# A change to a kernel

A Trainium2 kernel in raw Bass. Each change is traced through the code before it is run; then its result is given, and at the end why.

## The inputs

From the reference program:

~~~python
kernel_name = 'mk_conv_seq_d2_conv_nchw384_r4_aada41'
~~~

The reference program's inputs, by name, type and shape:

~~~text
x: float32 [32, 96, 32, 32]
L0_conv_key_v_input_reduction: float32 [32, 96, 32, 32]
L0_conv_wq: float32 [256, 96]
L0_conv_sq: float32 [256]
L0_conv_bq: float32 [256]
L0_conv_wkv: float32 [32, 96]
L0_conv_skv: float32 [32]
L0_conv_bkv: float32 [32]
L0_conv_wp: float32 [96, 256]
L0_conv_sp: float32 [96]
L0_conv_bp: float32 [96]
L0_conv_w1: float32 [384, 96]
L0_conv_s1: float32 [384]
L0_conv_b1: float32 [384]
L0_conv_wdw: float32 [384, 1, 3, 3]
L0_conv_bdw: float32 [384]
L0_conv_w2: float32 [96, 384]
L0_conv_s2: float32 [96]
L0_conv_b2: float32 [96]
L1_conv_g1: float32 [96]
L1_conv_b1: float32 [96]
L1_conv_Wc: float32 [96, 16, 3, 3]
L1_conv_g2: float32 [96]
L1_conv_b2: float32 [96]
L1_conv_w_fc1: float32 [96, 384]
L1_conv_b_fc1: float32 [384]
L1_conv_w_fc2: float32 [384, 96]
L1_conv_b_fc2: float32 [96]
~~~

## The kernel

This version passes the check below. Parts that the changes do not touch are left out, as marked.

~~~python
import numpy as np
from contextlib import ExitStack
import concourse.bass as bass
from concourse import mybir
F32, F16, BF16 = mybir.dt.float32, mybir.dt.float16, mybir.dt.bfloat16
ALU, ACT, AX = mybir.AluOpType, mybir.ActivationFunctionType, mybir.AxisListType
NIMG, CH, HW = 32, 96, 32
GROUPS, GC = 6, 16
PX, PY = 4, 2
AR, AC = HW // PY, HW // PX
BR, BC = AR + 1, AC + 1
CHUNK = 4
A_COLS, B_COLS = CHUNK * AR * AC, CHUNK * BR * BC
ITERS = 25
EPS = 1e-6
H_SCALE, W_SCALE, NU_SCALE = 2.0 ** 14, 2.0 ** 8, 2.0 ** -4
# ... lines 17 to 22 stand in the diff
        sb = lambda n, s, d=F32: ctx.enter_context(nc.sbuf_tensor("nn_" + n, s, d))
        sem = lambda n: ctx.enter_context(nc.semaphore("nn_" + n))
        wsum = sb("wsum", [128, GROUPS]); wrec = sb("wrec", [128, GROUPS])
        w1 = sb("w1", [128, 2, 2, 2, GROUPS, 128], F16)
        w2 = sb("w2", [128, 2, 2, 2, GROUPS, 128], F16)
        ident = sb("ident", [128, 128], F16)
        blk = sb("blk", [128, 8, GC])
        hf = [sb(f"hf{u}", [128, GROUPS, A_COLS]) for u in (0, 1)]
        wz1 = sb("wz1", [128, 3, GROUPS, 128], F16)
        wz2 = sb("wz2", [128, 3, GROUPS, 128], F16)
        hh = [sb(f"hh{u}", [128, GROUPS, CHUNK, BR, AC], F16) for u in (0, 1)]
        z1 = [sb(f"z1{u}", [128, GROUPS, A_COLS], F16) for u in (0, 1)]
        z2 = [sb(f"z2{u}", [128, GROUPS, CHUNK, BR, AC], F16) for u in (0, 1)]
        zn = sb("zn", [128, 2, GROUPS, CHUNK, BR, BC], F16)
        zn1, zn2 = zn[:, 0], zn[:, 1]
        hl = [sb(f"hl{u}", [128, GROUPS, A_COLS], F16) for u in (0, 1)]
        xs = [sb(f"xs{u}", [128, GROUPS, CHUNK, NB_B]) for u in (0, 1)]
        nh_flat = sb("nh", [128, GROUPS * B_COLS], F16)
        nl_flat = sb("nl", [128, GROUPS * B_COLS], F16)
        nh, nl = (t[:, :].rearrange("p (g i r c) -> p g i r c", g=GROUPS, i=CHUNK, r=BR) for t in (nh_flat, nl_flat))
        taps = lambda t: t.rearrange("p (g c s x) -> p g c s x", g=GROUPS, c=GC, s=4)
# ... lines 44 to 52 stand in the diff
        P1 = [ctx.enter_context(nc.psum_tensor(f"nn_P1{i}", [128, 2, 512], F32)) for i in range(2)]
        P2 = [ctx.enter_context(nc.psum_tensor(f"nn_P2{i}", [128, 512], F32)) for i in range(3)]
        PS = ctx.enter_context(nc.psum_tensor("nn_PS", [128, 512], F32))
        w_loaded, zeroed, w_step = map(sem, ("w_loaded", "zeroed", "w_step"))
        w_placed, w_turned, w_copied, mask_step, id_done, blk_done = map(sem, ("w_placed", "w_turned", "w_copied", "mask_step", "id_done", "blk_done"))
        w_packed = sem("w_packed")
        x_loaded = [sem(f"x_loaded{u}") for u in (0, 1)]
# ... lines 60 to 74 stand in the diff
        hi16 = np.float16(H_SCALE / CH)
        hi, lo = (float(np.array([v, v], np.float16).view(np.float32)[0]) for v in (hi16, H_SCALE / CH - float(hi16)))
        start_hh = lambda e, c: e.memset(hh[c][:, :, :, 0:AR].bitcast(F32), hi)
        start_hl = lambda e, c: e.memset(hl[c][:, :, :].bitcast(F32), lo)
        def start_z1(e, c):
            e.memset(z1[c][0:64, :, :].bitcast(F32), hi)
            return e.memset(z1[c][64:128, :, :].bitcast(F32), lo)
        def start_z2(e, c):
            e.memset(z2[c][0:64, :, :, 1:BR].bitcast(F32), hi)
            return e.memset(z2[c][64:128, :, :, 0:AR].bitcast(F32), hi)
# ... lines 85 to 94 left out
        def _(sp):
            sp.wait_ge(zeroed, 1)
            for g in range(GROUPS):
                sp.dma_start(wraw[0:16, g, :, 0:3, :], Wc[16 * g:16 * g + 16]).then_inc(w_loaded, 16)
            sp.wait_ge(w_loaded, 16 * GROUPS)
# ... lines 100 to 105 left out
            def pack_nu_hi(e, q, s):
                e.wait_ge(nu_hi[q], 2 * s + 2)
                e.dma_start(zn[64:128, :, 2 * q:2 * q + 2].rearrange("p z g i r c -> p z (g i r c)"),
                            nh[64:128, 2 * q:2 * q + 2].rearrange("p g i r c -> p (g i r c)").unsqueeze(1).broadcast_to((64, 2, 2 * B_COLS))).then_inc(nu_packed[q], 16)
                e.dma_start(flat(zn2, q)[0:64, :, 0:B_COLS - BC], flat(nh, q)[64:128, :, BC:B_COLS]).then_inc(nu_packed[q], 16)
# ... lines 111 to 143 stand in the diff
            def store_h(e, u, j):
# ... lines 145 to 163 stand in the diff
            with sp.Fori(0, PAIRS - 1) as j:
                pair(sp, j, True)
            pair(sp, PAIRS - 1, False)
            for u in (0, 1):
                sp.wait_ge(h_stored[u], 16 * GROUPS * PAIRS)
            for q in range(3):
                sp.wait_ge(h_packed[0][q], 64 * ITERS * PAIRS)
        @block.gpsimd
        def _(pool):
# ... lines 173 to 176 left out
            pool.memset(blk[:, :, :], 1.0 / H_SCALE).then_inc(mask_step, 1)
# ... lines 178 to 183 left out
            def add(e, c, g, d):
                e.wait_ge(h_raw, 6 * d + g + 1)
# ... lines 186 to 220 stand in the diff
                    e.wait_ge(h_stored[u], 96 * j + 96)
            def first(e, j):
                e.wait_ge(zeroed, 4)
                for c in (0, 1):
                    start_hh(e, c)
                    start_hl(e, c).then_inc(h_init_pool, 1)
                for c in (0, 1):
                    start = e.memset(hf[c][:, :, :], H_SCALE / CH)
                start.then_inc(h_init_pool, 1)
                for u in (0, 1):
                    e.wait_ge(x_loaded[u], 96 * j + 96)
            schedule(pool, first, slot, last)
        @block.scalar
# ... lines 234 to 296 stand in the diff
        @block.vector
# ... lines 298 to 305 stand in the diff
            dve.wait_ge(w_loaded, 16 * (GROUPS + PX * PY - 1))
            wf = wraw[:, :, :, :, :].rearrange("p g c s x -> p g (c s x)")
            fl = wraw[:, :, :, :, :].rearrange("p g c s x -> p (g c s x)")
            dve.scalar_tensor_tensor(fl, fl, -1.0, fl, ALU.mult, ALU.max).then_inc(w_step, 1)
            dve.wait_ge(w_step, 1)
            dve.tensor_reduce(wsum[:, :], wf, AX.X, ALU.add).then_inc(w_step, 1)
            dve.wait_ge(w_step, 2)
            dve.tensor_scalar(wsum[:, :], wsum[:, :], EPS, 1.0 / W_SCALE, ALU.max, ALU.mult).then_inc(w_step, 1)
# ... lines 314 to 316 left out
            for g in range(GROUPS):
                dve.tensor_scalar(wf[:, g, :], wf[:, g, :], wrec[:, g:g + 1], None, ALU.mult).then_inc(w_step, 1)
            dve.wait_ge(w_step, 4 + GROUPS)
            fh, fo = (t[:, :, :, :, :].rearrange("p g c s x -> p (g c s x)") for t in (whi, wlo))
            dve.tensor_copy(fh, fl).then_inc(w_step, 1)
            dve.wait_ge(w_step, 5 + GROUPS)
            dve.tensor_tensor(fo, fl, fh, ALU.subtract).then_inc(w_step, 1)
# ... lines 324 to 345 left out
                dve.tensor_copy(z[0:64, 2, :, :], w[near, 1, 0, 1, :, :]).then_inc(w_packed, 1)
                dve.tensor_copy(z[64:128, 2, :, :], w[near, 1, 1, 1, :, :]).then_inc(w_packed, 1)
# ... lines 348 to 434 stand in the diff
                for c in (0, 1):
# ... lines 436 to 450 stand in the diff
        @block.tensor
        def _(pe):
# ... lines 453 to 474 left out
            def reconstruct_near(u, k, out):
# ... lines 476 to 481 left out
                mm.then_inc(recon, 1)
            def correlate(k):
                for a in (0, 1):
                    for wp, dp in PASSES:
                        pe.matmul(P2[k % 3][:, :], w2[:, wp, a, 0, k, :], (nh, nl)[dp][:, k, :, 1 - a:1 - a + AR, 1:BC],
                                  start=(a, wp, dp) == (0, 0, 0), stop=False)
            def correlate_near(k):
                for a in (0, 1):
                    pe.matmul(P2[k % 3][:, :], wz2[:, a, k, :], zn1[:, k, :, 1 - a:1 - a + AR, 0:AC], start=False, stop=False)
                pe.matmul(P2[k % 3][:, :], wz2[:, 2, k, :], zn2[:, k, :, 0:AR, 0:AC], start=False, stop=True).then_inc(ratio, 1)
# ... lines 492 to 535 stand in the diff
MQ, HID = HEADS * KD, 4 * CH
PIX = HW * HW
HALF = PIX // 2
TAPS = 9
def attention_block(nc, x_in, wq, sq, bq, wkv, skv, bkv, wp, sp_, bp, w1, s1, b1, wdw, bdw, w2, s2, b2, g1, be1, x2_dram, xn_dram):
    ctx = ExitStack()
    with ctx:
        sb = lambda n, s, d=F32: ctx.enter_context(nc.sbuf_tensor("at_" + n, s, d))
# ... lines 544 to 550 left out
        s_xb = ctx.enter_context(nc.semaphore("at_xb"))
# ... lines 552 to 578 left out
        s_nd = ctx.enter_context(nc.semaphore("at_nd"))
        s_nl = ctx.enter_context(nc.semaphore("at_nl"))
# ... lines 581 to 602 left out
        s_xm = ctx.enter_context(nc.semaphore("at_xm"))
        s_xsum = ctx.enter_context(nc.semaphore("at_xsum"))
        s_nt = ctx.enter_context(nc.semaphore("at_nt"))
        s_nr = ctx.enter_context(nc.semaphore("at_nr"))
# ... lines 607 to 648 left out
        xm = [sb(f"xm{i}", [CH, HALF]) for i in (0, 1)]
        nd = sb("nd", [CH, HALF]); nl = sb("nl", [CH, HALF]); ny = sb("ny", [CH, HALF]); nt = sb("nt", [CH, HALF]); nr = sb("nr", [CH, HALF])
        xb = [sb(f"xb{p}", [CH, PX, PY, BR, BC]) for p in (0, 1)]
# ... lines 652 to 722 left out
        def _(e):
# ... lines 724 to 734 left out
            def step(e, i, p, t, conv, att, before):
                o = 1 - p; a = i + 1; ta = t + p
                first = isinstance(i, int) and i < 0
# ... lines 738 to 768 left out
                if att:
                    for h in (0, 1):
# ... lines 771 to 774 left out
                        e.tensor_tensor(inner(xp[o][1]), x1[o][:, HALF * h:HALF * h + HALF].rearrange("p (r c) -> p r c", c=HW),
                                        inner(xp[o][0]), ALU.subtract).then_inc(s_x1_lo, 1)
            images(e, step, lambda e: None)
        @block.scalar
        def _(e):
            e.preload_act_table_set("natural_log_exp_and_others")
            e.wait_ge(s_start, 1)
            def step(e, i, p, t, conv, att, before):
                o = 1 - p; a = i + 1; ta = t + p
                first = isinstance(i, int) and i < 0
                def relu(h, m):
                    u = 3 * h + m
                    e.wait_ge(s_conv, 6 * i + u + 1)
# ... lines 788 to 794 stand in the diff
                    if n == 1:
                        e.wait_ge(s_var, H + 1)
                        e.activation(vl[:, :], PL[0][0:CH, :], ACT.Ln, bias=eps_c[:, :]).then_inc(s_vl, 1)
# ... lines 798 to 805 stand in the diff
                    e.wait_ge(s_q, 4 * a + v + 1)
                    if not first or v >= 2:
                        e.wait_ge(s_e_lo, 4 * a + v - 1)
                    e.activation(e32[v % 2][:, :], PB[:, v % 2, :], ACT.Exp).then_inc(s_e32, 1)
                    e.wait_ge(s_e32, 4 * a + v + 1)
                    if not first:
                        e.wait_ge(s_at, 4 * a + v - 3)
                    e.activation(e16[0][:, v, :], e32[v % 2][:, :], ACT.Copy).then_inc(s_e_hi, 1)
                def s_inv(v):
# ... lines 815 to 817 left out
                    e.activation(sl[:, :], PA[:, 0, :], ACT.Ln).then_inc(s_s_l, 1)
# ... lines 819 to 821 left out
                    e.activation(sy[v % 2][:, :], sl[:, :], ACT.Exp, scale=-1.0).then_inc(s_s_y, 1)
                def a_hi(v):
# ... lines 824 to 826 left out
                    e.activation(a16[0][:, v, :], a32[v % 2][:, :], ACT.Copy).then_inc(s_a_hi, 1)
                H = 2 * i if conv else None
                if att:
# ... lines 830 to 832 left out
                    e.activation(x16[0][:, :], x32[o][:, :], ACT.Copy).then_inc(s_x_hi, 1)
                if conv: relu(0, 0)
                if att:
                    e.wait_ge(s_kcopy, a + 1)
                    if not first:
                        e.wait_ge(s_kt_psum, a)
                    e.activation(kk[0:32, :], PA[0:32, :, :].rearrange("p a b -> p (a b)"), ACT.Exp, bias=nkmax[:, :], accum_out=ksum[:, :]).then_inc(s_kexp, 1)
                    for r in (0, 1):
# ... lines 841 to 847 stand in the diff
                if conv: relu(0, 2)
# ... lines 849 to 855 stand in the diff
                if conv: relu(1, 2); norm(H, 1)
                if att:
                    a_hi(3)
                    for h in (0, 1):
                        e.wait_ge(s_x1, 2 * a + h + 1)
                        if not first and not (isinstance(i, int) and i < 1):
                            e.wait_ge(s_conv, 6 * (a - 1))
                        e.activation(xp[o][0][0:CH, 1 + 16 * h:17 + 16 * h, 1:HW + 1],
# ... lines 864 to 870 stand in the diff
                    if n == 1:
                        e.wait_ge(s_var, H + 1)
                        e.activation(vl[:, :], PL[0][0:CH, :], ACT.Ln, bias=eps_c[:, :]).then_inc(s_vl, 1)
# ... lines 874 to 890 stand in the diff
                last = e.memset(bd[h][:, :], 0.0)
            e.memset(mean_w[:, :], 1.0 / CH); e.memset(sum_w[:, :], 1.0 / X_SCALE)
# ... lines 893 to 897 left out
            for t_, c in [(wq_r[:, m, 0:CH], sq_c[:, m:m + 1]) for m in (0, 1)] + [(wkv_r[:, 0:CH], skv_c[:, :])] + \
                    [(w1_r[:, m, 0:CH], s1_c[:, m:m + 1]) for m in range(3)] + [(wp_r[:, :], sp_c[:, :]), (w2_r[:, :], s2_c[:, :])]:
                e.tensor_scalar(t_, t_, c, None, ALU.mult).then_inc(s_w_scaled, 1)
            e.wait_ge(s_w_scaled, 8)
            for q, (src, rows, k, hi, lo) in enumerate(turns):
                def tap(z):
# ... lines 904 to 906 left out
                    e.tensor_scalar(stage[z % 4][:, :], w1_r[:, m, :], wdw_c[:, m, t:t + 1], None, ALU.mult).then_inc(s_tap, 1)
# ... lines 908 to 918 left out
            def x2_make(H, o_or_p, h):
                e.wait_ge(s_mlp, H + 1)
                e.scalar_tensor_tensor(x2[h][:, :], PL[0][0:CH, :], b2_c[:, :], x1[o_or_p][:, HALF * h:HALF * h + HALF], ALU.add, ALU.add).then_inc(s_x2, 1)
            def norm_scale(H):
                e.wait_ge(s_vy, H + 1)
                e.scalar_tensor_tensor(va[:, :], PL[0][0:CH, :], 1e-6, vy[:, :], ALU.add, ALU.mult).then_inc(s_va, 1)
                e.wait_ge(s_va, H + 1)
                e.tensor_tensor(vb[:, :], va[:, :], vy[:, :], ALU.mult).then_inc(s_vb, 1)
                e.wait_ge(s_vb, H + 1)
                e.scalar_tensor_tensor(vr[:, :], vb[:, :], 3.0, vy[:, :], ALU.subtract, ALU.mult).then_inc(s_vr, 1)
                e.wait_ge(s_vr, H + 1)
                e.scalar_tensor_tensor(va[:, :], PL[1][0:CH, :], -0.5, vr[:, :], ALU.mult, ALU.mult).then_inc(s_xnorm, 1)
                e.wait_ge(s_xnorm, H + 1)
                e.tensor_scalar(vb[:, :], va[:, :], g1_c[:, :], be1_c[:, :], ALU.mult, ALU.add).then_inc(s_xaff, 1)
                e.wait_ge(s_xaff, H + 1)
            def norm_floor(H, h):
                e.tensor_scalar(xm[h][:, :], vb[:, :], EPS, None, ALU.max).then_inc(s_xm, 1)
            def sum_clamp(H):
                e.wait_ge(s_xsum, H + 1)
# ... lines 938 to 947 stand in the diff
                    for lo, xs_ in ((True, slice(0, 3)), (False, slice(3, 4))):
                        if lo:
                            w = lambda t_: v(t_).rearrange("c r (k x) -> c x r k", x=4)[:, 1:4]
                            out = xb[p][:, 0:3, y, r0:r0 + 8, 1:9]
# ... lines 952 to 958 stand in the diff
                def hidden_hi(h, m):
                    u = 3 * h + m
                    e.wait_ge(s_hd, 6 * i + u + 1)
                    if before:
                        e.wait_ge(s_mlp, 2 * i + h - 1)
                    e.tensor_copy(hd16[0][:, u, :], hd32[u % 2][:, :]).then_inc(s_hd_hi, 1)
                def q_max(r):
                    e.wait_ge(s_qt, 2 * a + r + 1)
                    if not first:
                        e.wait_ge(s_q_spread, 2 * a)
                    e.tensor_reduce(qm[:, 4 * r:4 * r + 4, :].rearrange("p t h -> p (t h)"), PBf.rearrange("p (g k) -> p g k", k=KD), AX.X, ALU.max).then_inc(s_q_max, 1)
                def s_newton(v):
                    e.wait_ge(s_s_y, 4 * a + v + 1)
                    e.tensor_tensor(st[:, :], PA[:, 0, :], sy[v % 2][:, :], ALU.mult).then_inc(s_s_t, 1)
                    e.wait_ge(s_s_t, 4 * a + v + 1)
                    e.scalar_tensor_tensor(sr[:, :], st[:, :], 2.0, sy[v % 2][:, :], ALU.subtract, ALU.mult, reverse0=True).then_inc(s_s_r, 1)
# ... lines 975 to 1048 left out
        def _(e):
# ... lines 1050 to 1073 left out
            def step(e, i, p, t, conv, att, before):
                o = 1 - p; a = i + 1
                first = isinstance(i, int) and i < 0
# ... lines 1077 to 1164 left out
def token_mlp(nc, x2_dram, h_dram, g2, be2, wf1, bf1, wf2, bf2, out):
    ctx = ExitStack()
    with ctx:
        sb = lambda n, s, d=F32: ctx.enter_context(nc.sbuf_tensor("ml_" + n, s, d))
# ... lines 1169 to 1227 left out
        def _(e):
# ... lines 1229 to 1241 left out
            def norm(b, p, early):
                if not (isinstance(b, int) and b == B - 1):
                    load(b + 1, 1 - p, isinstance(b, int) and b == 0)
# ... lines 1245 to 1254 left out
        def _(e):
# ... lines 1256 to 1258 left out
            def norm(b, p, early):
                for u in range(UNITS):
                    e.wait_ge(s_yn_hi, UNITS * b + u + 1)
                    if not early:
                        e.wait_ge(s_fc1, 3 * (UNITS * (b - 2) + u) + 3)
                    e.tensor_tensor(y16[1][:, p, u, :], yn[u % 2][:, :], y16[0][:, p, u, :], ALU.subtract).then_inc(s_yn_lo, 1)
# ... lines 1265 to 1274 left out
        def _(e):
            e.wait_ge(s_ready, 1)
            def norm(b, p, early):
# ... lines 1278 to 1324 left out
        def _(e):
# ... lines 1326 to 1340 left out
            def norm(b, p, early):
                for v in (0, 1):
                    i = 2 * p + v
                    e.wait_ge(s_hn, 4 * b + 2 * v + 2)
                    e.wait_ge(s_x_loaded[i], 8 * (b - p) + 16)
                    if not early:
                        e.wait_ge(s_out, UNITS * (b - 2) + 2 * v + 2)
                    e.tensor_tensor(yt[i][:, :], hn[v][:, :], xt[i][:, :], ALU.add).then_inc(s_y, 1)
                for u in range(UNITS):
                    n = UNITS * b + u
                    e.wait_ge(s_vy, n + 1)
                    e.scalar_tensor_tensor(va[:, :], PV[u % 2][0:CH, :], 1e-5, vy[u % 2][:, :], ALU.add, ALU.mult).then_inc(s_va, 1)
                    e.wait_ge(s_va, n + 1)
                    e.tensor_tensor(vb[:, :], va[:, :], vy[u % 2][:, :], ALU.mult).then_inc(s_vb, 1)
                    e.wait_ge(s_vb, n + 1)
                    e.scalar_tensor_tensor(vr[:, :], vb[:, :], 3.0, vy[u % 2][:, :], ALU.subtract, ALU.mult).then_inc(s_vr, 1)
                    e.wait_ge(s_vr, n + 1)
                    if not (isinstance(b, int) and b == 0 and u < 2):
                        e.wait_ge(s_yn_lo, n - 1)
                    e.scalar_tensor_tensor(yn[u % 2][:, :], PX_[u % 2][0:CH, :], -0.5, vr[:, :], ALU.mult, ALU.mult).then_inc(s_yn, 1)
                    e.wait_ge(s_yn, n + 1)
# ... lines 1362 to 1379 left out
        def _(e):
# ... lines 1381 to 1386 left out
            def norm(b, p, early):
                def variance(u):
                    n = UNITS * b + u
                    e.wait_ge(s_sqr, n + 1)
                    if not (isinstance(b, int) and b == 0 and u < 2):
                        e.wait_ge(s_va, n - 1)
                    e.matmul(PV[u % 2][0:CH, :], mean_w[:, :], sqr[u % 2][:, :], start=True, stop=True).then_inc(s_var, 1)
                for u in range(UNITS):
                    n = UNITS * b + u
                    if u % 2 == 0:
                        e.wait_ge(s_y, 2 * b + u // 2 + 1)
                    if not (isinstance(b, int) and b == 0 and u < 2):
                        e.wait_ge(s_yn, n - 1)
                    e.matmul(PX_[u % 2][0:CH, :], centre[:, :], yt[2 * p + u // 2][:, HALF * (u % 2):HALF * (u % 2) + HALF], start=True, stop=True).then_inc(s_centred, 1)
                    if u % 2 == 1:
                        variance(u - 1); variance(u)
# ... lines 1403 to 1445 left out
~~~

## The check

Each version is built for the chip and then run in the instruction-level simulator with its race detector on. The run must end, and the outputs must be finite and agree with the reference within bounds. A version can fail by a data race, a semaphore race, a deadlock, NaN or inf, wrong values, a read of memory that it has not written, or a refusal by the build. The simulator fills memory that was never written with NaN and refuses most reads of bytes that still belong to an earlier tile. The race detector takes semaphore waits and drains, with what follows from them, as order. Queue order serves between TensorE's matmuls and transposes, except in the row-tile case below; on another engine it does not order a compute instruction's write after an earlier compute instruction's read, whatever the distance. It also counts as data races, when nothing orders them, two engines on one PSUM bank and 32-partition quadrant, reads included; two matmuls from different row tiles of one tiling mode into one bank and quadrant; and two Pool instructions in which different Q7 cores both read or both write the same 16 partitions, the cores being counted from each operand's start partition. A wait on an engine's compute instruction covers its earlier compute instructions. Most reads of SBUF or PSUM bytes last written under another tensor's name are refused, padding included.

## Change 1, to the kernel above

~~~diff
--- before.py
+++ after.py
@@ -17,6 +17,7 @@
 X_SCALE = H_SCALE * W_SCALE * NU_SCALE
 NB_A, NB_B = AR * AC, BR * BC
 RING = 3
+OUTSIDE = 2.0 ** 36
 def nnmf(nc, Wc, x_dram, h_dram):
     ctx = ExitStack()
     with ctx:
@@ -44,9 +45,7 @@
         n_taps = GROUPS * GC * 4 * 3
         wraw = taps(nl_flat[:, 0:2 * n_taps].bitcast(F32))
         whi, wlo = taps(nh_flat[:, 0:n_taps]), taps(nh_flat[:, n_taps:2 * n_taps])
-        dd = [sb(f"dd{i}", [128, B_COLS]) for i in range(RING)]
         yy = [sb(f"yy{i}", [128, B_COLS]) for i in range(RING)]
-        xy = [sb(f"xy{i}", [128, B_COLS]) for i in range(RING)]
         low_c = sb("low_c", [128, 2])
         acc = [sb(f"acc{u}", [128, A_COLS]) for u in (0, 1)]
         sc, sy, sr = (sb(n, [128, A_COLS]) for n in ("sc", "sy", "sr"))
@@ -60,15 +59,19 @@
         h_stored = [sem(f"h_stored{u}") for u in (0, 1)]
         h_packed = [[sem(f"h_packed{u}{q}") for q in range(3)] for u in (0, 1)]
         nu_packed = [sem(f"nu_packed{q}") for q in range(3)]
-        recon, clamped, logged, inverted, newton, x_over, nu_done, nu_lo = map(sem, ("recon", "clamped", "logged", "inverted", "newton", "x_over", "nu_done", "nu_lo"))
+        recon, weighed, logged, inverted, nu_back, nu_lo = map(sem, ("recon", "weighed", "logged", "inverted", "nu_back", "nu_lo"))
         nu_hi = [sem(f"nu_hi{q}") for q in range(3)]
-        ratio, h_raw, summed, total, s_clamp, s_log, s_inv, s_refined = map(sem, ("ratio", "hraw", "summed", "total", "sclamp", "slog", "sinv", "s_refined"))
-        h_norm, h_hi, h_lo, h_init, h_init_pool, sum_done = map(sem, ("h_norm", "h_hi", "h_lo", "h_init", "h_init_pool", "sum_done"))
+        ratio, h_raw, summed, total, s_clamp, s_log, s_inv, s_back, s_refined = map(sem, ("ratio", "hraw", "summed", "total", "sclamp", "slog", "sinv", "s_back", "s_refined"))
+        h_near, h_far, h_hi, h_lo, h_init, h_init_pool, sum_done = map(sem, ("h_near", "h_far", "h_hi", "h_lo", "h_init", "h_init_pool", "sum_done"))
         block = ctx.enter_context(nc.Block())
         SLOTS = 2 * ITERS
         PAIRS = NIMG // (2 * CHUNK)
         Pv = [p[:, :, 0:B_COLS // 2] for p in P1]
-        half = lambda t: t[:, :].rearrange("p (b n) -> p b n", b=2)
+        half = lambda t: t.rearrange("p (b n) -> p b n", b=2)
+        flat_nu = lambda t, k: t[:, k].rearrange("p i r c -> p (i r c)")
+        inside = lambda c, q: hh[c][:, 2 * q:2 * q + 2, :, 0:AR].rearrange("p g i r c -> p (g i) (r c)")
+        blocks = lambda t, q: t[:, 2 * q:2 * q + 2, :].rearrange("p g (i n) -> p (g i) n", i=CHUNK)
+        S_LOW = EPS * X_SCALE / H_SCALE
         def PT(q):
             bank = (P1[0][:, 0, :], P1[0][:, 1, :], P1[1][:, 0, :], P1[1][:, 1, :])[q % 4]
             return bank.bitcast(F16)[:, 0:512]
@@ -111,33 +114,32 @@
             def pack_nu_lo(e, q, s):
                 e.wait_ge(nu_lo, 6 * s + 2 * q + 2)
                 e.dma_start(flat(zn1, q)[0:64], flat(nl, q)[64:128]).then_inc(nu_packed[q], 16)
-            def pack_h_hi(e, c, q, norms):
+            def pack_h_hi(e, c, q, splits):
                 k = 2 * q
-                e.wait_ge(h_hi, 6 * norms + k + 2)
-                e.dma_start(z1[c][0:64, k:k + 2].rearrange("p g (i n) -> p (g i) n", i=CHUNK),
-                            hh[c][0:64, k:k + 2, :, 0:AR].rearrange("p g i r c -> p (g i) (r c)")).then_inc(h_packed[c][q], 16)
+                e.wait_ge(h_hi, 3 * splits + q + 1)
+                e.dma_start(z1[c][0:64, k:k + 2].rearrange("p g (i n) -> p (g i) n", i=CHUNK), inside(c, q)[0:64]).then_inc(h_packed[c][q], 16)
                 e.dma_start(flat(z2[c], q)[0:64, :, AC:], flat(hh[c], q)[0:64, :, 0:CHUNK * BR * AC - AC]).then_inc(h_packed[c][q], 16)
                 e.dma_start(flat(z2[c], q)[64:128], flat(hh[c], q)[0:64]).then_inc(h_packed[c][q], 16)
-            def pack_h_lo(e, c, q, norms):
+            def pack_h_lo(e, c, q, splits):
                 k = 2 * q
-                e.wait_ge(h_lo, 6 * norms + k + 2)
+                e.wait_ge(h_lo, 3 * splits + q + 1)
                 e.dma_start(z1[c][64:128, k:k + 2, :], hl[c][0:64, k:k + 2, :]).then_inc(h_packed[c][q], 16)
-            def slot(e, u, s, m, depth, packed):
-                if depth == 2:
-                    pack_h_hi(e, u, 2, m - 2)
-                    pack_h_lo(e, u, 2, m - 2)
-                pack_nu_hi(e, 0, s)
-                pack_nu_lo(e, 0, s)
-                pack_nu_hi(e, 1, s)
-                pack_nu_lo(e, 1, s)
-                if depth:
-                    pack_h_hi(e, 1 - u, 0, m - 1)
-                    pack_h_lo(e, 1 - u, 0, m - 1)
+            def slot(e, u, s, m, depth):
+                o = 1 - u
+                for q in (0, 1):
+                    pack_nu_hi(e, q, s)
+                    pack_nu_lo(e, q, s)
+                if depth:
+                    pack_h_hi(e, o, 0, m - 1)
+                    pack_h_lo(e, o, 0, m - 1)
+                    pack_h_hi(e, o, 1, m - 1)
                 pack_nu_hi(e, 2, s)
+                if depth:
+                    pack_h_lo(e, o, 1, m - 1)
                 pack_nu_lo(e, 2, s)
                 if depth:
-                    pack_h_hi(e, 1 - u, 1, m - 1)
-                    pack_h_lo(e, 1 - u, 1, m - 1)
+                    pack_h_hi(e, o, 2, m - 1)
+                    pack_h_lo(e, o, 2, m - 1)
             def load_x(e, u, j):
                 for g in range(GROUPS):
                     e.dma_start(xs[u][:, g, :, :], x_dram[bass.ds(8 * j + 4 * u, 4), g].rearrange("i p n -> p i n")).then_inc(x_loaded[u], 16)
@@ -145,19 +147,18 @@
                 for g in range(GROUPS):
                     e.dma_start(h_dram[bass.ds(8 * j + 4 * u, 4), g].rearrange("i p n -> p i n"), hf[u][:, g, :].rearrange("p (i n) -> p i n", i=4)).then_inc(h_stored[u], 16)
             def pair(e, j, more):
-                slot(e, 0, SLOTS * j, 0, 0, 0)
-                slot(e, 1, SLOTS * j + 1, (SLOTS - 1) * j + 1, 1, 0)
+                slot(e, 0, SLOTS * j, 0, 0)
+                slot(e, 1, SLOTS * j + 1, (SLOTS - 1) * j + 1, 1)
                 with e.Fori(1, ITERS) as i:
-                    slot(e, 0, SLOTS * j + 2 * i, (SLOTS - 1) * j + 2 * i, 2, 0)
-                    slot(e, 1, SLOTS * j + 2 * i + 1, (SLOTS - 1) * j + 2 * i + 1, 2, 0)
-                pack_h_hi(e, 0, 2, (SLOTS - 1) * j + SLOTS - 2)
-                pack_h_lo(e, 0, 2, (SLOTS - 1) * j + SLOTS - 2)
+                    slot(e, 0, SLOTS * j + 2 * i, (SLOTS - 1) * j + 2 * i, 2)
+                    slot(e, 1, SLOTS * j + 2 * i + 1, (SLOTS - 1) * j + 2 * i + 1, 2)
                 if more:
                     for u in (0, 1):
-                        e.wait_ge(x_over, 6 * SLOTS * j + 6 * SLOTS - 6 * (1 - u))
+                        e.wait_ge(weighed, 6 * SLOTS * j + 6 * SLOTS - 6 * (1 - u))
                         load_x(e, u, j + 1)
                 for u in (0, 1):
-                    e.wait_ge(h_norm, 6 * SLOTS * j + 6 * SLOTS - 6 * (1 - u))
+                    e.wait_ge(h_near, SLOTS * j + SLOTS - (1 - u))
+                    e.wait_ge(h_far, 2 * SLOTS * j + 2 * SLOTS - 2 * (1 - u))
                     store_h(e, u, j)
             for u in (0, 1):
                 load_x(sp, u, 0)
@@ -186,35 +187,29 @@
                 if g > 1:
                     e.wait_ge(summed, 4 * d + g - 1)
                 e.tensor_tensor(acc[c][:, :], (acc[c][:, :] if g > 1 else hf[c][:, 0, :]), hf[c][:, g, :], ALU.add).then_inc(summed, 1)
-            def times_x(e, u, k, s, depth):
-                if depth or k >= RING:
-                    e.wait_ge(nu_lo, 6 * s + k - RING + 1)
-                e.wait_ge(inverted, 6 * s + k + 1)
-                e.tensor_tensor(xy[k % RING][:, :], xs[u][:, k, :, :].rearrange("p i n -> p (i n)"), yy[k % RING][:, :], ALU.mult).then_inc(x_over, 1)
-            def nu_low(e, k, s):
-                e.wait_ge(nu_hi[k // 2], 2 * s + k % 2 + 1)
-                e.tensor_tensor(nl[:, k].rearrange("p i r c -> p (i r c)"), xy[k % RING][:, :],
-                                nh[:, k].rearrange("p i r c -> p (i r c)"), ALU.subtract).then_inc(nu_lo, 1)
+            def normalise(e, c, q, s):
+                e.wait_ge(s_refined, s)
+                e.tensor_tensor(hf[c][:, 2 * q:2 * q + 2, :], hf[c][:, 2 * q:2 * q + 2, :], sr[:, :].unsqueeze(1).broadcast_to((128, 2, A_COLS)), ALU.mult).then_inc(h_far, 1)
+            def low(e, c, q, splits):
+                e.wait_ge(h_hi, 3 * splits + q + 1)
+                e.tensor_tensor(hl[c][:, 2 * q:2 * q + 2, :].rearrange("p g (i n) -> p (g i) n", i=CHUNK), blocks(hf[c], q), inside(c, q), ALU.subtract).then_inc(h_lo, 1)
             def slot(e, u, s, m, depth, packed):
-                times_x(e, u, 0, s, depth)
-                if depth:
-                    add(e, 1 - u, 4, s - 1)
-                nu_low(e, 0, s)
-                times_x(e, u, 1, s, depth)
-                times_x(e, u, 2, s, depth)
-                nu_low(e, 1, s)
-                nu_low(e, 2, s)
-                times_x(e, u, 3, s, depth)
-                times_x(e, u, 4, s, depth)
-                nu_low(e, 3, s)
-                times_x(e, u, 5, s, depth)
-                nu_low(e, 4, s)
+                o = 1 - u
+                if depth:
+                    add(e, o, 4, s - 1)
+                    normalise(e, o, 1, s)
+                    low(e, o, 0, m - 1)
+                    normalise(e, o, 2, s)
                 add(e, u, 1, s)
-                nu_low(e, 5, s)
+                if depth:
+                    low(e, o, 1, m - 1)
+                    low(e, o, 2, m - 1)
                 add(e, u, 2, s)
                 add(e, u, 3, s)
             def last(e, s, m, j):
                 add(e, 1, 4, s - 1)
+                normalise(e, 1, 1, s)
+                normalise(e, 1, 2, s)
                 for q in range(3):
                     e.wait_ge(h_packed[0][q], 64 * ITERS * j + 64 * ITERS)
                 for u in (0, 1):
@@ -234,63 +229,60 @@
         def _(act):
             act.preload_act_table_set("natural_log_exp_and_others")
             act.wait_ge(zeroed, 2)
+            def logarithm(e, k, s, depth):
+                n = 6 * s
+                e.wait_ge(weighed, n + k + 1)
+                if depth or k >= RING:
+                    e.wait_ge(nu_lo, n + k - RING + 1)
+                e.activation(half(yy[k % RING][:, :]), Pv[k % 2], ACT.Ln).then_inc(logged, 1)
+            def exponential(e, k, s):
+                e.wait_ge(logged, 6 * s + k + 1)
+                e.activation(yy[k % RING][:, :], yy[k % RING][:, :], ACT.Exp, scale=-1.0).then_inc(inverted, 1)
             def nu_high(e, k, s):
-                e.wait_ge(nu_done, 6 * s + k + 1)
-                e.activation(nh[:, k].rearrange("p i r c -> p (i r c)"), xy[k % RING][:, :], ACT.Copy).then_inc(nu_hi[k // 2], 1)
-            def split(e, c, g, norms):
-                e.wait_ge(h_norm, 6 * norms + g + 1)
-                e.activation(hh[c][:, g, :, 0:AR].rearrange("p i r c -> p i (r c)"),
-                             hf[c][:, g, :].rearrange("p (i n) -> p i n", i=CHUNK), ACT.Copy).then_inc(h_hi, 1)
+                e.wait_ge(inverted, 6 * s + k + 1)
+                e.activation(flat_nu(nh, k), yy[k % RING][:, :], ACT.Copy).then_inc(nu_hi[k // 2], 1)
+            def invert(e, k, s, depth):
+                logarithm(e, k, s, depth)
+                exponential(e, k, s)
+                nu_high(e, k, s)
+            def split(e, c, q, s):
+                if q:
+                    e.wait_ge(h_far, 2 * s - 2 + q)
+                else:
+                    e.wait_ge(h_near, s)
+                e.activation(inside(c, q), blocks(hf[c], q), ACT.Copy).then_inc(h_hi, 1)
+            def clamp_sum(e, s):
+                e.wait_ge(total, s)
+                e.activation(sc[:, :], PS[:, :], ACT.Relu, bias=low_c[:, 0:1]).then_inc(s_clamp, 1)
             def log_sum(e, s):
                 e.wait_ge(s_clamp, s)
-                e.activation(sy[:, :], sc[:, :], ACT.Ln).then_inc(s_log, 1)
+                e.activation(sy[:, :], sc[:, :], ACT.Ln, bias=low_c[:, 1:2]).then_inc(s_log, 1)
             def exp_sum(e, s):
                 e.wait_ge(s_log, s)
                 e.activation(sy[:, :], sy[:, :], ACT.Exp, scale=-1.0).then_inc(s_inv, 1)
-            def clamp(e, k, s, depth):
-                n = 6 * s
-                e.wait_ge(recon, n + k + 1)
-                if depth or k >= RING:
-                    e.wait_ge(nu_done, n + k - RING + 1)
-                e.activation(half(dd[k % RING]), Pv[k % 2], ACT.Relu, bias=low_c[:, 0:1]).then_inc(clamped, 1)
-            def logarithm(e, k, s):
-                n = 6 * s
-                e.wait_ge(clamped, n + k + 1)
-                e.activation(yy[k % RING][:, :], dd[k % RING][:, :], ACT.Ln, bias=low_c[:, 1:2]).then_inc(logged, 1)
-            def exponential(e, k, s):
-                n = 6 * s
-                e.wait_ge(logged, n + k + 1)
-                e.activation(yy[k % RING][:, :], yy[k % RING][:, :], ACT.Exp, scale=-1.0).then_inc(inverted, 1)
-            def invert(e, k, s, depth):
-                clamp(e, k, s, depth)
-                logarithm(e, k, s)
-                exponential(e, k, s)
             def slot(e, u, s, m, depth, packed):
+                o = 1 - u
                 invert(e, 0, s, depth)
-                nu_high(e, 0, s)
                 invert(e, 1, s, depth)
-                invert(e, 2, s, depth)
-                nu_high(e, 1, s)
-                clamp(e, 3, s, depth)
+                if depth:
+                    clamp_sum(e, s)
+                logarithm(e, 2, s, depth)
                 if depth:
                     log_sum(e, s)
-                logarithm(e, 3, s)
+                exponential(e, 2, s)
                 if depth:
                     exp_sum(e, s)
-                exponential(e, 3, s)
+                nu_high(e, 2, s)
+                invert(e, 3, s, depth)
+                if depth:
+                    split(e, o, 0, s)
+                    split(e, o, 1, s)
                 invert(e, 4, s, depth)
                 invert(e, 5, s, depth)
                 if depth:
-                    split(e, 1 - u, 0, s - 1)
-                    split(e, 1 - u, 1, s - 1)
-                nu_high(e, 4, s)
-                nu_high(e, 5, s)
-                if depth:
-                    split(e, 1 - u, 2, s - 1)
-                    split(e, 1 - u, 3, s - 1)
-                    split(e, 1 - u, 4, s - 1)
-                    split(e, 1 - u, 5, s - 1)
+                    split(e, o, 2, s)
             def last(e, s, m, j):
+                clamp_sum(e, s)
                 log_sum(e, s)
                 exp_sum(e, s)
             schedule(act, lambda e, j: None, slot, last)
@@ -298,8 +290,8 @@
         def _(dve):
             dve.memset(wraw[:, :, :, :, :], 0.0).then_inc(zeroed, 1)
             dve.memset(w1[:, :, :, :, :, :].bitcast(F32), 0.0)
-            dve.memset(low_c[:, 0:1], -EPS * H_SCALE * W_SCALE)
-            dve.memset(low_c[:, 1:2], EPS * H_SCALE * W_SCALE).then_inc(zeroed, 1)
+            dve.memset(low_c[:, 0:1], -S_LOW)
+            dve.memset(low_c[:, 1:2], S_LOW).then_inc(zeroed, 1)
             for u in (0, 1):
                 dve.memset(hh[u][:, :, :, :, :].bitcast(F32), 0.0)
                 dve.memset(z2[u][:, :, :, :, :].bitcast(F32), 0.0).then_inc(zeroed, 1)
@@ -348,87 +340,59 @@
             def update(e, c, g, d):
                 e.wait_ge(ratio, 6 * d + g + 1)
                 e.tensor_tensor(hf[c][:, g, :], P2[g % 3][:, :], hf[c][:, g, :], ALU.mult).then_inc(h_raw, 1)
-            def clamp_sum(e, c, s):
-                e.wait_ge(total, s)
-                e.tensor_scalar(sc[:, :], PS[:, :], EPS * X_SCALE / H_SCALE, None, ALU.max).then_inc(s_clamp, 1)
             def last_add(e, c, s):
                 e.wait_ge(summed, 4 * s)
                 e.wait_ge(h_raw, 6 * s)
                 e.tensor_tensor(acc[c][:, :], acc[c][:, :], hf[c][:, 5, :], ALU.add).then_inc(sum_done, 1)
             def refine_sum(e, s):
                 e.wait_ge(s_inv, s)
-                e.tensor_tensor(sc[:, :], sc[:, :], sy[:, :], ALU.mult).then_inc(s_refined, 1)
-                e.wait_ge(s_refined, 2 * s - 1)
+                e.scalar_tensor_tensor(sc[:, :], PS[:, :], S_LOW, sy[:, :], ALU.max, ALU.mult).then_inc(s_back, 1)
+                e.wait_ge(s_back, s)
                 e.scalar_tensor_tensor(sr[:, :], sc[:, :], 2.0, sy[:, :], ALU.subtract, ALU.mult, reverse0=True).then_inc(s_refined, 1)
-                e.wait_ge(s_refined, 2 * s)
-            def normalise(e, c, g):
-                e.tensor_tensor(hf[c][:, g, :], hf[c][:, g, :], sr[:, :], ALU.mult).then_inc(h_norm, 1)
-            def low(e, c, g, norms):
-                e.wait_ge(h_hi, 6 * norms + g + 1)
-                e.tensor_tensor(hl[c][:, g, :].rearrange("p (i n) -> p i n", i=CHUNK), hf[c][:, g, :].rearrange("p (i n) -> p i n", i=CHUNK),
-                                hh[c][:, g, :, 0:AR].rearrange("p i r c -> p i (r c)"), ALU.subtract).then_inc(h_lo, 1)
+            def normalise(e, c, s):
+                e.wait_ge(s_refined, s)
+                e.tensor_tensor(hf[c][:, 0:2, :], hf[c][:, 0:2, :], sr[:, :].unsqueeze(1).broadcast_to((128, 2, A_COLS)), ALU.mult).then_inc(h_near, 1)
+            def weigh(e, u, k, s):
+                e.wait_ge(recon, 6 * s + k + 1)
+                e.scalar_tensor_tensor(Pv[k % 2], Pv[k % 2], EPS * H_SCALE * W_SCALE, half(xs[u][:, k, :, :].rearrange("p i n -> p (i n)")),
+                                       ALU.max, ALU.mult).then_inc(weighed, 1)
             def residual(e, k, s):
-                e.wait_ge(inverted, 6 * s + k + 1)
-                e.scalar_tensor_tensor(dd[k % RING][:, :], dd[k % RING][:, :], EPS * H_SCALE * W_SCALE, yy[k % RING][:, :],
-                                       ALU.add, ALU.mult).then_inc(newton, 1)
+                e.wait_ge(nu_hi[k // 2], 2 * s + k % 2 + 1)
+                e.tensor_tensor(Pv[k % 2], Pv[k % 2], half(flat_nu(nh, k)), ALU.mult).then_inc(nu_back, 1)
+            def nu_low(e, k, s):
+                e.wait_ge(nu_back, 6 * s + k + 1)
+                e.scalar_tensor_tensor(half(flat_nu(nl, k)), Pv[k % 2], 1.0, half(yy[k % RING][:, :]),
+                                       ALU.subtract, ALU.mult, reverse0=True).then_inc(nu_lo, 1)
             def finish_nu(e, k, s):
-                e.wait_ge(x_over, 6 * s + k + 1)
-                e.wait_ge(newton, 6 * s + k + 1)
-                e.scalar_tensor_tensor(xy[k % RING][:, :], dd[k % RING][:, :], 2.0, xy[k % RING][:, :],
-                                       ALU.subtract, ALU.mult, reverse0=True).then_inc(nu_done, 1)
-            def nu_high(e, k, s):
-                e.wait_ge(nu_done, 6 * s + k + 1)
-                e.tensor_copy(nh[:, k].rearrange("p i r c -> p (i r c)"), xy[k % RING][:, :]).then_inc(nu_hi[k // 2], 1)
+                residual(e, k, s)
+                nu_low(e, k, s)
             def slot(e, u, s, m, depth, packed):
                 o = 1 - u
-                residual(e, 0, s)
+                weigh(e, u, 0, s)
+                finish_nu(e, 0, s)
+                weigh(e, u, 1, s)
                 if depth:
                     update(e, o, 4, s - 1)
-                finish_nu(e, 0, s)
-                if depth == 2:
-                    low(e, u, 4, m - 2)
-                if depth:
                     update(e, o, 5, s - 1)
-                if depth == 2:
-                    low(e, u, 5, m - 2)
-                if depth:
                     last_add(e, o, s)
-                residual(e, 1, s)
                 finish_nu(e, 1, s)
-                if depth:
-                    clamp_sum(e, o, s)
-                residual(e, 2, s)
+                weigh(e, u, 2, s)
+                weigh(e, u, 3, s)
+                if depth:
+                    refine_sum(e, s)
                 finish_nu(e, 2, s)
-                nu_high(e, 2, s)
-                if depth:
-                    refine_sum(e, s)
-                residual(e, 3, s)
-                if depth:
-                    normalise(e, o, 0)
-                    normalise(e, o, 1)
-                finish_nu(e, 3, s)
-                if depth:
-                    normalise(e, o, 2)
-                nu_high(e, 3, s)
-                residual(e, 4, s)
-                residual(e, 5, s)
-                if not depth:
+                if depth:
+                    normalise(e, o, s)
+                else:
                     e.wait_ge(h_init_pool, 3 * packed + 3)
                 update(e, u, 0, s)
+                finish_nu(e, 3, s)
+                update(e, u, 1, s)
+                weigh(e, u, 4, s)
+                weigh(e, u, 5, s)
                 finish_nu(e, 4, s)
-                update(e, u, 1, s)
-                if depth:
-                    low(e, o, 0, m - 1)
-                    low(e, o, 1, m - 1)
                 finish_nu(e, 5, s)
-                if depth:
-                    normalise(e, o, 3)
-                    normalise(e, o, 4)
-                    normalise(e, o, 5)
-                    low(e, o, 2, m - 1)
                 update(e, u, 2, s)
-                if depth:
-                    low(e, o, 3, m - 1)
                 update(e, u, 3, s)
             def first(e, j):
                 e.wait_ge(zeroed, 4)
@@ -436,15 +400,11 @@
                     start_z1(e, c)
                     start_z2(e, c).then_inc(h_init, 1)
             def last(e, s, m, j):
-                low(e, 0, 4, m - 2)
-                low(e, 0, 5, m - 2)
                 update(e, 1, 4, s - 1)
                 update(e, 1, 5, s - 1)
                 last_add(e, 1, s)
-                clamp_sum(e, 1, s)
                 refine_sum(e, s)
-                for g in range(6):
-                    normalise(e, 1, g)
+                normalise(e, 1, s)
                 for q in range(3):
                     e.wait_ge(h_packed[0][q], 64 * ITERS * j + 64 * ITERS)
             schedule(dve, first, slot, last)
@@ -492,44 +452,54 @@
             def sum_up(e, c, s):
                 e.wait_ge(sum_done, s)
                 e.matmul(PS[:, :], blk[:, :, :].rearrange("p x c -> p (x c)"), acc[c][:, :], start=True, stop=True).then_inc(total, 1)
-            def recon_group(e, u, k, s, m, depth, packed, sum_it=False):
+            def recon_group(e, u, k, s, m, depth, packed):
                 if depth or k >= 2:
-                    e.wait_ge(clamped, 6 * s + k - 1)
+                    e.wait_ge(nu_lo, 6 * s + k - 1)
                 if depth == 2:
-                    e.wait_ge(h_lo, 6 * m - 12 + k + 1)
+                    e.wait_ge(h_lo, 3 * m - 6 + k // 2 + 1)
                 out = reconstruct(u, k)
-                if sum_it and depth:
-                    sum_up(e, 1 - u, s)
                 if depth == 2:
                     e.wait_ge(h_packed[u][k // 2], 64 * packed)
                 reconstruct_near(u, k, out)
-            def correlate_pair(e, q, s, first=False):
-                for g in (2 * q, 2 * q + 1):
-                    e.wait_ge(nu_lo, 6 * s + g + 1)
-                    if not first or g >= 3:
-                        e.wait_ge(h_raw, 6 * s + g - 2)
-                    correlate(g)
-                e.wait_ge(nu_packed[q], 48 * s + 48)
-                correlate_near(2 * q)
-                correlate_near(2 * q + 1)
+            def correlate_group(e, g, s, first=False):
+                e.wait_ge(nu_lo, 6 * s + g + 1)
+                if not first or g >= 3:
+                    e.wait_ge(h_raw, 6 * s + g - 2)
+                correlate(g)
+            def close_group(e, g, s):
+                e.wait_ge(nu_packed[g // 2], 48 * s + 48)
+                correlate_near(g)
             def slot(e, u, s, m, depth, packed):
                 if depth == 1:
                     e.wait_ge(h_init, 2 * packed + 2)
                 recon_group(e, u, 0, s, m, depth, packed)
                 if depth:
-                    correlate_pair(e, 2, s - 1)
+                    correlate_group(e, 4, s - 1)
                 recon_group(e, u, 1, s, m, depth, packed)
+                if depth:
+                    close_group(e, 4, s - 1)
+                    correlate_group(e, 5, s - 1)
+                    close_group(e, 5, s - 1)
                 recon_group(e, u, 2, s, m, depth, packed)
-                recon_group(e, u, 3, s, m, depth, packed, sum_it=True)
+                if depth:
+                    sum_up(e, 1 - u, s)
+                recon_group(e, u, 3, s, m, depth, packed)
+                for g in (0, 1):
+                    correlate_group(e, g, s, first=not depth)
+                    close_group(e, g, s)
                 recon_group(e, u, 4, s, m, depth, packed)
                 recon_group(e, u, 5, s, m, depth, packed)
-                correlate_pair(e, 0, s, first=not depth)
-                correlate_pair(e, 1, s, first=not depth)
+                for g in (2, 3):
+                    correlate_group(e, g, s, first=not depth)
+                    close_group(e, g, s)
             def first(e, j):
                 e.wait_ge(h_init, 2 * j + 1)
                 e.wait_ge(h_init_pool, 3 * j + 2)
             def last(e, s, m, j):
-                correlate_pair(e, 2, s - 1)
+                correlate_group(e, 4, s - 1)
+                correlate_group(e, 5, s - 1)
+                close_group(e, 4, s - 1)
+                close_group(e, 5, s - 1)
                 sum_up(e, 1, s)
             schedule(pe, first, slot, last)
 HEADS, KD = 8, 32
@@ -788,7 +758,7 @@
                     if before or u >= 2:
                         e.wait_ge(s_hd_lo, 6 * i + u - 1)
                     e.activation(hd32[u % 2][:, :], PC[u % 2][:, :], ACT.Relu, bias=bdw_c[:, m:m + 1]).then_inc(s_hd, 1)
-                def norm(H, n):
+                def norm(H, n, h=None):
                     if n == 0:
                         e.wait_ge(s_centred, H + 1)
                         e.activation(sqr[:, :], PL[1][0:CH, :], ACT.Square).then_inc(s_sqr, 1)
@@ -798,8 +768,8 @@
                         e.wait_ge(s_vl, H + 1)
                         e.activation(vy[:, :], vl[:, :], ACT.Exp, scale=-0.5).then_inc(s_vy, 1)
                     if n == 2:
-                        e.wait_ge(s_nd, H + 1)
-                        e.activation(nl[:, :], nd[:, :], ACT.Ln).then_inc(s_nl, 1)
+                        e.wait_ge(s_xm, H + 1)
+                        e.activation(nl[:, :], xm[h][:, :], ACT.Ln).then_inc(s_nl, 1)
                         e.wait_ge(s_nl, H + 1)
                         e.activation(ny[:, :], nl[:, :], ACT.Exp, scale=-1.0).then_inc(s_ny, 1)
                 def q_exp(v):
@@ -841,7 +811,7 @@
                         e.wait_ge(s_q_max, 2 * a + r + 1)
                         e.activation(qe[:, 4 * r:4 * r + 4, :, :].rearrange("p t h k -> p (t h) k"),
                                      qm[:, 4 * r:4 * r + 4, :].rearrange("p t h -> p (t h)").unsqueeze(2).to_broadcast([128, 32, KD]), ACT.Copy).then_inc(s_q_spread, 1)
-                if before: norm(H - 2, 2)
+                if before: norm(H - 2, 2, 0)
                 if conv: relu(0, 1)
                 if before: norm(H - 1, 0)
                 if att: q_exp(0); q_exp(1)
@@ -849,7 +819,7 @@
                 if before: norm(H - 1, 1)
                 if att: q_exp(2); q_exp(3)
                 if conv: relu(1, 0)
-                if before: norm(H - 1, 2)
+                if before: norm(H - 1, 2, 1)
                 if att: s_inv(0); s_inv(1); a_hi(0)
                 if conv: relu(1, 1); norm(H, 0)
                 if att: a_hi(1); s_inv(2); s_inv(3); a_hi(2)
@@ -864,7 +834,7 @@
                                      x1[o][:, HALF * h:HALF * h + HALF].rearrange("p (r c) -> p r c", c=HW), ACT.Copy).then_inc(s_x1_hi, 1)
             def tail(e):
                 H = 2 * NIMG - 2
-                def norm(H, n):
+                def norm(H, n, h=None):
                     if n == 0:
                         e.wait_ge(s_centred, H + 1)
                         e.activation(sqr[:, :], PL[1][0:CH, :], ACT.Square).then_inc(s_sqr, 1)
@@ -874,17 +844,17 @@
                         e.wait_ge(s_vl, H + 1)
                         e.activation(vy[:, :], vl[:, :], ACT.Exp, scale=-0.5).then_inc(s_vy, 1)
                     if n == 2:
-                        e.wait_ge(s_nd, H + 1)
-                        e.activation(nl[:, :], nd[:, :], ACT.Ln).then_inc(s_nl, 1)
+                        e.wait_ge(s_xm, H + 1)
+                        e.activation(nl[:, :], xm[h][:, :], ACT.Ln).then_inc(s_nl, 1)
                         e.wait_ge(s_nl, H + 1)
                         e.activation(ny[:, :], nl[:, :], ACT.Exp, scale=-1.0).then_inc(s_ny, 1)
-                norm(H, 2); norm(H + 1, 0); norm(H + 1, 1); norm(H + 1, 2)
+                norm(H, 2, 0); norm(H + 1, 0); norm(H + 1, 1); norm(H + 1, 2, 1)
             images(e, step, tail)
         @block.vector
         def _(e):
             for p in (0, 1):
                 e.memset(x32[p][CH:CH + 1, :], 1.0)
-                e.memset(xb[p][:, :, :, :, :], 0.0)
+                e.memset(xb[p][:, :, :, :, :], OUTSIDE)
                 for h in (0, 1):
                     last = e.memset(xp[p][h][:, :, :], 0.0)
             for h in (0, 1):
@@ -938,10 +908,10 @@
                 e.tensor_scalar(nd[:, :], PL[1][0:CH, :], EPS / X_SCALE, None, ALU.max).then_inc(s_nd, 1)
             def divide(H, h, p):
                 e.wait_ge(s_ny, H + 1)
-                e.tensor_tensor(nt[:, :], nd[:, :], ny[:, :], ALU.mult).then_inc(s_nt, 1)
+                e.tensor_tensor(nt[:, :], xm[h][:, :], ny[:, :], ALU.mult).then_inc(s_nt, 1)
                 e.wait_ge(s_nt, H + 1)
                 e.scalar_tensor_tensor(nr[:, :], nt[:, :], 2.0, ny[:, :], ALU.subtract, ALU.mult, reverse0=True).then_inc(s_nr, 1)
-                e.wait_ge(s_nr, H + 1)
+                e.wait_ge(s_nr, H + 1); e.wait_ge(s_nd, H + 1)
                 for y in (0, 1):
                     r0 = 8 * h + (1 - y if y == 0 else 0)
                     v = lambda t_: t_[:, :].rearrange("c (r y n) -> c y r n", y=2, n=HW)[:, 1 - y]
@@ -952,7 +922,7 @@
                         else:
                             w = lambda t_: v(t_).rearrange("c r (k x) -> c x r k", x=4)[:, 0:1]
                             out = xb[p][:, 3:4, y, r0:r0 + 8, 0:8]
-                        e.tensor_tensor(out, w(xm[h]), w(nr), ALU.mult).then_inc(s_xb, 1)
+                        e.tensor_tensor(out, w(nd), w(nr), ALU.mult).then_inc(s_xb, 1)
             def step(e, i, p, t, conv, att, before):
                 o = 1 - p; a = i + 1; ta = t + p
                 first = isinstance(i, int) and i < 0
~~~

### Trace

1. Hunks in diff order.
- Constants: adds `OUTSIDE = 2.0 ** 36`.
- Buffers: drops `dd` and `xy`, keeps `yy` as a ring of 3.
- Semaphores: `clamped, newton, x_over, nu_done` go and `weighed, nu_back, s_back` come. `h_norm` is split into `h_near` and `h_far`.
- SP: the packing DMAs wait on `3*splits+q+1`. The reload of x waits on `weighed`.
- Pool: drops `times_x` and `nu_low`. Gains `normalise` of groups 2..5 and `low` by pairs.
- ACT: Ln straight from `Pv[k % 2]`, Exp, `nu_high`, pair `split`, `clamp_sum`.
- DVE: `weigh` and `residual` rewrite `P1` in place. `nu_low`, `refine_sum` and `normalise` of groups 0..1 are changed.
- PE: `recon_group` waits on `nu_lo`, and the correlations go group by group.
- Attention: Ln of `xm[h]`, `xb` padding 2^36, and `xb = nd/xm` instead of `xm/nd`.

2. Values. `divide` now writes `nd * nr`, with nr the refined 1/xm, so x arrives inverted. `weigh` gives max(d, floor)·(sum/x), and Exp(-Ln) gives nu. `residual` forms P·nh and `nu_low` forms (1 - P·nh)·yy, which is the low correction. Does the padding still act as zero? d has a floor near 4.2, so the product is at least about 2^38. Its reciprocal in F16 is 0, and nl = (1-0)·2^-38 also rounds to 0. The upper end near 2^58 stays finite. The arithmetic holds.

3. Operand legality. `weigh` takes one PSUM tensor, `Pv`, and one SBUF tensor, `xs`, and writes F32 PSUM. `residual` takes PSUM and F16 SBUF. The Trainium skill's PSUM page allows a VectorE instruction one PSUM tensor input and 4-byte PSUM writes, so both are legal. Pool touches `hf`, `sr`, `hl`, `hh` and `acc`, all in SBUF. SBUF use shrinks.

4. P1 life, slot s. PE writes k and raises `recon`; DVE weighs at `recon >= 6s+k+1`. ACT reads at `weighed >= 6s+k+1`. DVE `residual` waits for `nu_hi`, which follows that Ln, and `nu_low` raises `nu_lo`. PE writes k+2 at `nu_lo >= 6s+(k+2)-1 = 6s+k+1`. In the next slot k=0 waits for 6s+5, group 4, the last user of `P1[0]`; k=1 waits for 6s+6. Is there a bank conflict? Every access of one pair of banks is chained, so no.

5. Deadlock in DVE order. `weigh` 2 and 3 need recon 2 (`nu_lo` 6s+1) and recon 3 (6s+2); `finish_nu` 0 and 1 come before both. `weigh` 4 and 5 need 6s+3 and 6s+4; `finish_nu` 2 and 3 come first. Between slots, `update(e, o, 4)` needs PE to close group 4 after recon 1, and recon 1 needs only `nu_lo` 6s from the slot before. No cycle appears.

6. The `yy` ring: ACT writes k after `nu_lo >= 6s+k-2`, which covers group k-3, the last reader of the slot. Slot 0 skips this for k<3 when depth is 0; with j>0 the earlier pair's readers were followed by later DVE work that ACT waits for through `weighed`. Closed.

7. Sum: `clamp_sum` reads PS on ACT at `total >= s`. DVE reads PS only after `s_inv >= s`, two ACT steps later. The next `sum_up` needs `sum_done`, from a DVE instruction behind `refine_sum`'s PS read, whose completion `s_back` was waited for. Closed.

8. h split counts. For slot s, Pool raises `h_far` to 2s-1 and 2s. ACT waits for `h_near >= s`, `2s-1` and `2s`. `h_hi` rises 3 per split, and `low`, SP and PE use `3*splits+q+1`; PE's `3*m-6+k//2+1` is the same count with splits = m-2. `last` makes normalisations without splits, and SLOTS-1 splits per pair match `(SLOTS - 1) * j`. Consistent.

9. `xs`. Who reads it now? Before, only Pool's `times_x` read it, and Pool's `first` ends with `e.wait_ge(x_loaded[u], 96 * j + 96)`. Now the only reader is DVE's `weigh`, whose sole wait is `e.wait_ge(recon, 6 * s + k + 1)`. DVE's `first` holds `e.wait_ge(zeroed, 4)` and the `start_z1`/`start_z2` memsets, with no `x_loaded`. DVE's `slot` has none either.

10. Does another wait carry the order? At s=0, k=0, `recon` 1 comes from PE, which waited on `h_init >= 2j+1` and `h_init_pool >= 3j+2`. Pool raises `h_init_pool` for its `hl` memsets and then for `hf`, all before the two `x_loaded` waits, so neither count covers the load. PE's depth 0 `recon_group` waits on nothing of Pool's later work. ACT's `first` is `lambda e, j: None`. SP issues `load_x` and its printed code waits on no `x_loaded`. DVE's later `e.wait_ge(h_init_pool, 3 * packed + 3)` comes after four weighs, and that increment also precedes Pool's waits.

11. By the Trainium skill's DMA page, data is known to have landed only once the completion semaphore's full increment has arrived. So the six DMA writes into `xs[0]` and DVE's first read are unordered. The weight preparation may make the load finish first in time, but elapsed time is no order to the detector. For j=1 SP reloads `xs[u]` after `weighed`. The body of `schedule` is left out; the printed callbacks carry the load wait themselves, in Pool's only.

12. Attention. `nd` is now read by the `xb` products, after `e.wait_ge(s_nd, H + 1)`. ACT's `ny` rewrite hangs on `s_xm` instead of `s_nd`. Whether `norm_floor(H+1)` follows `divide(H)` on DVE lies in left-out lines, so nothing is claimed there.

13. Weighing. Values, banks, counts and progress close. The moved read of `xs` has lost its only load wait, on every schedule, from the first weigh of the first pair. The forecast is a data race between the x load DMA and DVE. A read of unwritten `xs` is possible only if the load is late, and ranks below it.

Verdict before the run: it fails with a data race (chance of passing: 6 in 100).

### Result

The version failed with a data race.

~~~text
RaceCondition: Single-core race (core 0)
READ(nn_xs0) without proper synchronization with prior op WRITE(nn_xs0) that updates nn_x_loaded0 to 16, but this READ only waited on nn_x_loaded0 >= 0. The prior op is SDMA packets on HWDGE queue of SP (qSPDynamicHW) engines 0,1,2,3,4,5,6,7,8,9,10,11,12,13,14,15 (#397 on engine 0).
Prior Instruction I-4804 :  SP DMACopy out=[dt.float32@nn_xs0_set:[[3672, 128], [153, 4], [1, 153]]] in=[dt.float32@xn_scratch_set:[[153, 128], [117504, 4], [1, 153]]] queue=qSPDynamicHW mode=Copy oob_is_err=True cce_op=AluOpType.bypass single_packet=False ant_dge_precooked=True  update:S[nn_x_loaded0]+=16
Current Instruction I-6081 : DVE TensorScalarPtr wait:S[nn_recon]>=R[DVE_tmp_6078] out=[dt.float32@nn_P10_set:[[1024, 128], [512, 2], [1, 306]]] in=[dt.float32@nn_P10_set:[[1024, 128], [512, 2], [1, 306]], 4.194304, dt.float32@nn_xs0_set:[[3672, 128], [1, 612]]] op0=AluOpType.max reverse0=False op1=AluOpType.mult reverse1=False apply_transpose=False is_tensor_scalar_addr=False is_scalar_tensor_tensor=True is_tensor_tensor_scan=False negate_second_output=False  update:S[nn_weighed]++1
~~~

## Trying a fix

Steps 9 to 11 found this fault. The message's WRITE(nn_xs0), I-4804, is SP's load raising nn_x_loaded0 to 16. I-6081 is DVE's `weigh`, which waits on nn_recon alone, hence its nn_x_loaded0 >= 0. DVE's `first` must wait for 96 on both `x_loaded` semaphores.

~~~diff
--- before.py
+++ after.py
@@ -400,4 +400,6 @@
                     start_z1(e, c)
                     start_z2(e, c).then_inc(h_init, 1)
+                for u in (0, 1):
+                    e.wait_ge(x_loaded[u], 96 * j + 96)
             def last(e, s, m, j):
                 update(e, 1, 4, s - 1)
~~~

Each pair's weighs now follow all six loads of both `xs` buffers. SP issues the next load after `weighed`, before it stores `hf`, so DVE's wait can end and later increments are ordered after it. Pool's waits stay; their counted increments also precede the reload through DVE. The remaining risk is in what the failing run did not reach. Chance of passing: 77 in 100.

The patched version passed the check.

The pass confirms that the missing load wait was the fault and shows no second one, in `nd` and `ny` neither; the patched version was not run on a chip. It cures the fault. "must wait for 96 on both" is too strong: the target is `96 * j + 96`, and slot 0 reads `xs[0]` alone. Its weighs now wait for the `xs[1]` load as well. Pool no longer reads `xs`, so its waits guard no read of its own.

## Why change 1 failed

The deciding rule comes from the Trainium skill's DMA page: a load's data is known to have landed only at the full semaphore increment. Before the change, Pool's own `x_loaded` waits stood ahead of its `times_x` reads. Change 1 moved the read to DVE's `weigh`, which waits on `recon` alone, and no count behind `recon` 1 covers the load. A chip could therefore multiply by old or unwritten bytes in `xs` in the first pair. How often that would happen was not measured.

The trace in hindsight. Steps 9 and 10 decided it.

Step 5 has a false clause: "recon 1 needs only `nu_lo` 6s". At depth 2 `recon_group` also waits for `h_lo` at 3m-5 and for `h_packed[u][0]` at `64 * packed`. PE also issues it behind `correlate_group(e, 4, s - 1)`. The deadlock question was thus closed on too few waits, though the patched version leaves that order unchanged and ran to the end.

Step 2's "near 2^58" is `OUTSIDE * H_SCALE * W_SCALE`. Step 12 rightly left the order of `norm_floor` and `divide` open. The patch does not touch those lines, and the patched version passed in the simulator.

To carry over. When a change moves the read of a DMA-loaded buffer to another engine, check that the wait on the load semaphore moves with it, or that the new reader waits for something that is signalled only after that load wait.
